# A change to a kernel

A Trainium2 kernel in raw Bass. Each change is traced through the code before it is run; then its result is given, and at the end why.

## The inputs

From the reference program:

~~~python
kernel_name = 'mk_decoder_preln_d1_seqx_r8_3b52e6'
~~~

The reference program's inputs, by name, type and shape:

~~~text
x: float32 [16, 64, 256]
ctx_512: float32 [16, 64, 64]
L0_attn_wq_codes: float32 [256, 2048]
L0_attn_wq_scales: float32 [8, 2048]
L0_attn_bq: float32 [2048]
L0_attn_wk_codes: float32 [256, 2048]
L0_attn_wk_scales: float32 [8, 2048]
L0_attn_bk: float32 [2048]
L0_attn_wv_codes: float32 [256, 2048]
L0_attn_wv_scales: float32 [8, 2048]
L0_attn_bv: float32 [2048]
L0_attn_wo_codes: float32 [2048, 256]
L0_attn_wo_scales: float32 [64, 256]
L0_attn_bo: float32 [256]
L0_xattn_Wq: float32 [2048, 256]
L0_xattn_w_kc_q: float32 [16, 128, 192]
L0_xattn_w_kc_kv: float32 [16, 128, 64]
L0_xattn_W_qr: float32 [16, 192, 64]
L0_xattn_W_kr: float32 [16, 64, 64]
L0_xattn_Wo: float32 [256, 2048]
L0_ffn_Wg: float32 [16, 256]
L0_ffn_W1: float32 [16, 176, 256]
L0_ffn_W3: float32 [16, 176, 256]
L0_ffn_W2: float32 [16, 256, 176]
L0_ffn_Ws1: float32 [352, 256]
L0_ffn_Ws3: float32 [352, 256]
L0_ffn_Ws2: float32 [256, 352]
~~~

## The kernel

This version passes the check below. Parts that the changes do not touch are left out, as marked.

~~~python
from contextlib import ExitStack
import concourse.bass as bass
from concourse import mybir
F = mybir.dt.float32
R = mybir.dt.float32r
ALU = mybir.AluOpType
ACT = mybir.ActivationFunctionType
AX = mybir.AxisListType.X
NT = 8
NH = 16
NU = 18
INV_SQRT_D = 128.0 ** -0.5
NE = 16
NB = 47
CAP = 1024
SPARE = NE * CAP
ROW = 258
EW_E = 2432
# ... lines 19 to 25 stand in the diff
          (0, 1, 0, 2, 0, 1, 1),
          (0, 1, 0, 2, 0, 1, 2)),)
REST = 3, 7, 9, 11, 13
# ... lines 29 to 37 left out
        done += 1
def routing(n):
    t0, some = GROUPS[n]
# ... lines 41 to 78 stand in the diff
    yield [("block_turn", 0), ("block_turn", 1)]
    for s in range(NB + 2):
        step = []
# ... lines 82 to 93 left out
        if 2 <= s and BEFORE + s - 2 < NE:
            step += [("expert", BEFORE + s - 2)]
        yield step
def cross_order(g, fill, plan):
# ... lines 98 to 116 stand in the diff
    yield ("context",)
    for i in range(4):
        yield from [("v", 0, i), ("v_out", 0, i)]
    for c in range(8):
        if c == 0:
            yield ("weights_qk", 1)
        if c == 0:
            yield from [("scores", 0), ("warm", 20), ("exp", 0), ("qk", 1, 0), ("probs", 0)]
            yield from [("qk", 1, 1), ("qk", 1, 2), ("qk", 1, 3)]
        elif c < 7:
            yield from [("scores", c), ("qk", c + 1, 0), ("exp", c), ("qk", c + 1, 1), ("probs", c)]
            yield from [("qk", c + 1, 2), ("qk", c + 1, 3)]
# ... lines 129 to 131 left out
        if c < 3:
            yield ("weights_vo", c + 1)
        if c < 2:
            yield from [("load_w", c + 2), ("weights_qk", c + 2)]
        for i in range(6):
# ... lines 137 to 140 left out
            elif 1 < i < 5 and c < 7:
                yield from [("values", c, i - 1), ("v", c + 1, i - 1), ("v_out", c + 1, i - 1)]
            elif 1 <= i < 5:
                yield from [("values", c, i - 1), ("query_weights", 3 + i)]
            if i >= 2:
                yield ("outs", c, i - 2)
        if c == 0:
            yield ("context_turn",)
# ... lines 149 to 157 stand in the diff
        if c >= 4:
            yield from [("clear", 2 * c - 8), ("clear", 2 * c - 7)]
    yield ("load13",)
# ... lines 161 to 167 stand in the diff
    yield from cross_order(0, latent_order(1), PLANS[0])
    yield from [("load2",)] + [("expert_in", i) for i in range(EARLY)] + [("pad",), ("split2",)]
    yield from second_half()
# ... lines 171 to 176 left out
class Engine:
    def __init__(self, eng):
        self.eng, self.seen = eng, {}
    def wait_ge(self, sem, n):
        if n > self.seen.get(sem.name, 0):
            self.eng.wait_ge(sem, n)
            self.seen[sem.name] = n
class Banks:
    def __init__(self, ap, sem):
        self.ap = [ap[:, 512 * b:512 * b + 512] for b in range(8)]
        self.full = [sem(f"bank{b}_full") for b in range(8)]
        self.drained = [sem(f"bank{b}_drained") for b in range(8)]
        self.turn, self.slot = [0] * 8, {}
    def place(self, b, *name):
        self.turn[b] += 1
        self.slot[name] = b, self.turn[b]
        return self.ap[b], self.turn[b] - 1
    def of(self, *name):
        return self.ap[self.slot[name][0]]
# ... lines 196 to 198 left out
    def emptied(self, *name):
        b, n = self.slot[name]
        return self.drained[b], n
    def drain(self, *name):
        return self.drained[self.slot[name][0]]
# ... lines 204 to 209 left out
def program(nc, x, codes, scl, woc, wos, bq, bk, bv, bo, tabs, cks, tri, plan, empty, kvc, wqr, wkr, kckv, wot,
            wqx, kcq, wg, w13, w2, ex, out):
    with ExitStack() as ctx:
# ... lines 213 to 225 left out
        xs = keep("xs", [128, NT, 256])
# ... lines 227 to 233 left out
        sm = keep("sm", [128, 1024])
# ... lines 235 to 243 left out
        bst = keep("bst", [128, 4, 8])
        half = keep("half", [128, 1])
        eps = keep("eps", [128, 1])
        rst = keep("rst", [128, 4])
# ... lines 248 to 250 left out
        xh = keep("xh", [128, 4, 256])
# ... lines 252 to 265 left out
        def beside(name, shape, dt=F):
            size = 4
            for d in shape[1:]:
                size *= d
            places[0] += (size + 31) // 32 * 32
            assert places[0] <= slot(4)
            return at(name, places[0] - (size + 31) // 32 * 32, shape, dt)
        u32, i32 = mybir.dt.uint32, mybir.dt.int32
        sm2 = beside("sm2", [128, 1024])
        gTl = [beside(f"gTl{i}", [128, 384], R) for i in range(2)]
        oh, prod = beside("oh", [128, 4, 4, 16]), beside("prod", [128, 4, 4, 16])
        ex_l, sc, mk2 = beside("ex_l", [128, 4, 16]), beside("sc", [128, 4, 16]), beside("mk2", [128, 4, 16])
        gm, gv, gi = beside("gm", [128, 4, 8]), beside("gv", [128, 4, 8]), beside("gi", [128, 4, 8], u32)
        tv, ti = beside("tv", [128, 4, 8]), beside("ti", [128, 4, 8], u32)
        gif, tif = beside("gif", [128, 4, 2]), beside("tif", [128, 4, 4])
        gsel, gneg = beside("gsel", [128, 4, 2, 4]), beside("gneg", [128, 4, 4])
        g4, rsel = beside("g4", [128, 4]), beside("rsel", [128, 4, 4])
# ... lines 283 to 289 stand in the diff
        w13r = at("w13r", slot(6) + 22272, [128, 2, 704])
        EW = at("EW", E0, [128, NE * EW_E], R)
        exr = [at(f"exr{i}", slot(EXPERT_AT[i]) + 4 * 1216, [128, 1216]) for i in range(NE)]
# ... lines 293 to 334 left out
        ring = [kv_at]
# ... lines 336 to 359 left out
        ps = Banks(psum, sem)
# ... lines 361 to 368 left out
        d_ex = [sem(f"expert{i}_in") for i in range(NE)]
# ... lines 370 to 376 left out
        s_bn, s_mv, s_var, s_rstd, s_xh, s_xT_hi = (sem(n) for n in ("bn", "mean_var", "var_eps", "rstd", "xhat",
# ... lines 378 to 387 left out
        s_less, s_top, s_cum, s_dst = sem("route_less"), sem("route_top"), sem("choices_before"), sem("return_rows")
        s_copies, s_mask, s_disp, s_meta, s_pos, s_table = (sem(n) for n in ("copies", "mask", "dispatch", "meta",
                                                                             "positions", "table"))
        s_rows, s_ex_hi, s_ex_pool, s_ex_dve = sem("row_numbers"), sem("ex_hi"), sem("ex_by_pool"), sem("ex_by_dve")
        s_bsl, s_bx_hi, s_bt_hi, s_yb, s_one = (sem(n) for n in ("bsilu", "bx_hi", "bt_hi", "y_block", "one"))
        s_shared, s_sum4 = sem("shared"), sem("sum4")
        s_sl, s_sl2, s_gt_hi, s_down, s_y = sem("silu"), sem("silu2"), sem("gt_hi"), sem("down"), sem("y")
        def wqk(hq, h):
            return (s_wqk_dve, 1 + (h >= 2)) if hq == 0 else (s_wqk_dve, 3) if hq == 1 else (s_wqk_pool, hq - 1)
        def wv(hq):
            return (s_wv_dve, 1) if hq == 0 else (s_wv_pool, hq)
# ... lines 399 to 405 stand in the diff
            ring = [0, 0, (0, 1, 4, 5)]
            def take(*name):
                b = ring[2][ring[0] % len(ring[2])]
                ring[0] += 1
                if b >= 6:
                    te.wait_ge(s_x2, 8)
                ap, n = ps.place(b, *name)
                te.wait_ge(ps.drained[b], n)
                return b, ap
            def warm(n):
# ... lines 416 to 418 left out
            def norm_turn(s, t):
                b, ap = take("xT", s, t)
                te.wait_ge(s_ident, 1)
                te.wait_ge(s_xh, 8 * s + t + 1)
                pe.transpose(ap[:, 0:128], xh[:, t % 4, 0:128], ident[:, :])
                pe.transpose(ap[:, 128:256], xh[:, t % 4, 128:256], ident[:, :]).then_inc(ps.full[b], 1)
            def qk(c, h):
# ... lines 426 to 429 left out
                for m in range(2):
# ... lines 431 to 437 left out
                    mm.then_inc(ps.full[b], 1)
# ... lines 439 to 450 left out
            def scores(c):
# ... lines 452 to 454 left out
                sides = [ps.place(2 + n, "s", c, n) for n in range(2)]
# ... lines 456 to 505 left out
            def bias():
# ... lines 507 to 515 left out
            def query_key_blocks():
# ... lines 517 to 524 left out
            def out_blocks():
                for q in range(4):
# ... lines 527 to 533 left out
                    mm.then_inc(ps.full[b], 1)
            def query_weights(m):
                for h in (2 * m, 2 * m + 1):
# ... lines 537 to 542 left out
                    mm.then_inc(ps.full[b], 1)
            def rotate(g, j):
# ... lines 545 to 550 left out
                for half_, (b, ap) in enumerate(both):
# ... lines 552 to 557 left out
                    mm.then_inc(ps.full[b], 1)
            def latent(g, hp):
                q, pair = divmod(hp, 2)
                j0 = 3 * q + pair
                b, ap = take("lat", g, hp)
# ... lines 563 to 574 left out
                mm.then_inc(ps.full[b], 1)
            def cross_scores(t):
# ... lines 577 to 586 stand in the diff
                        mm = pe.matmul(sides[n][0][64 * q:64 * q + 64, col:col + 128],
# ... lines 588 to 594 stand in the diff
                    te.wait_ge(s_cp, 2 * t + n + 1)
                    for k in range(4):
                        mm = pe.transpose(ap[:, 128 * k:128 * k + 128],
                                          sm_of(t)[:, 512 * n + 128 * k:512 * n + 128 * k + 128], ident[:, :])
                    mm.then_inc(ps.full[b], 1)
            def cross_values(t):
                for q in range(2):
                    b, ap = take("cv", t, q)
                    te.wait_ge(*ps.emptied("ct", t, 0))
                    te.wait_ge(*ps.emptied("ct", t, 1))
                    pe.matmul(ap, kv2[:, 2 * t + q, :], PX[:, q, :, :].rearrange("p h s -> p (h s)"),
                              start=True, stop=True).then_inc(ps.full[b], 1)
            def cross_out(t):
                b, ap = take("co", t)
                te.wait_ge(*ps.emptied("cv", t, 0))
                te.wait_ge(*ps.emptied("cv", t, 1))
                te.wait_ge(*ps.emptied("fb", 3))
                for hp in range(8):
# ... lines 613 to 619 stand in the diff
                te.wait_ge(s_gate, 2)
                for t in range(t0, t0 + some):
                    te.wait_ge(*ps.emptied("xT", 2, t))
                    k = 0
                    for kt in range(2):
                        for w, xp in ((wgh, xTh), (wgh, xTl), (wgl, xTh)):
                            mm = pe.matmul(ap[:, 16 * (t - t0):16 * (t - t0) + 16], xp[:, kt, 128 * t:128 * t + 128],
                                           w[:, kt, 0:16], start=(k == 0), stop=(k == 5))
# ... lines 628 to 662 stand in the diff
                        mm = pe.matmul(ap[:, 0:256], gp[t % 2][:, 128 * c:128 * c + 128], w[:, c, :],
                                       start=(k == 0), stop=(k == 8))
                        k += 1
                mm.then_inc(ps.full[b], 1)
            def rank(n):
                t0, some = GROUPS[n]
                b, ap = take("rank", n)
# ... lines 670 to 672 left out
                ones = one[:, :].to_broadcast([128, 128])
# ... lines 674 to 679 left out
                mm.then_inc(ps.full[b], 1)
            def table(part):
                if part == 1:
# ... lines 683 to 687 left out
                    mm.then_inc(ps.full[b], 1)
            def block_turn(b):
                ap, free = ps.place(b % 2, "bx", b)
                te.wait_ge(ps.drained[b % 2], free)
                te.wait_ge(d_xg[b % 8], 16 * (b // 8 + 1))
                pe.transpose(ap[:, 0:128], xg[b % 8][:, 0:128], ident[:, :])
                pe.transpose(ap[:, 128:256], xg[b % 8][:, 128:256], ident[:, :]).then_inc(ps.full[b % 2], 1)
            weights = {}
            def block_hidden(b):
                ap, free = ps.place(2 + b % 2, "bh", b)
                te.wait_ge(ps.drained[2 + b % 2], free)
                te.wait_ge(*ps.emptied("table"))
# ... lines 700 to 705 left out
                for kt in range(2):
                    for xp, o in ((xgh, 0), (xgl, 0), (xgh, 1216)):
                        mm = pe.matmul(ap[:, 0:352], xp[b % 2][:, 128 * kt:128 * kt + 128],
                                       EW[:, bass.ds(weights[b] + (o + 352 * kt), 352)], start=(k == 0), stop=(k == 5))
                        k += 1
                mm.then_inc(ps.full[2 + b % 2], 1)
            def block_back(b):
                ap, free = ps.place(4 + b % 2, "bt", b)
                te.wait_ge(ps.drained[4 + b % 2], free)
# ... lines 715 to 717 left out
                pe.transpose(ap[0:64, 128:256], bgg[b % 2][:, 128:192], ident[:, :]).then_inc(ps.full[4 + b % 2], 1)
            def block_down(b):
                ap, free = ps.place(6 + b % 2, "by", b)
                te.wait_ge(ps.drained[6 + b % 2], free)
                te.wait_ge(*ps.emptied("bt", b))
                hi, lo = bth[b % 2], btl[b % 2]
                w = weights[b]
                pe.matmul(ap[:, 0:256], hi[:, 0:128], EW[:, bass.ds(w + 704, 256)], start=True, stop=False)
# ... lines 726 to 732 stand in the diff
                    "query_key_blocks": query_key_blocks, "out_blocks": out_blocks,
                    "query_weights": query_weights, "rotate": rotate, "latent": latent,
                    "cross_scores": cross_scores, "cross_turn": cross_turn, "cross_values": cross_values,
                    "cross_out": cross_out, "pad": pad, "widen": widen, "logits": logits, "hidden": hidden,
                    "turn_hidden": turn_hidden, "down": down, "rank": rank, "table": table,
                    "block_turn": block_turn, "block_hidden": block_hidden, "block_back": block_back,
                    "block_down": block_down}
            for name, *where in ORDER:
                if name in part:
                    part[name](*where)
        def scalar_program():
# ... lines 744 to 750 left out
            def norm_turn(s, t):
# ... lines 752 to 758 left out
            def qk(c, h):
# ... lines 760 to 763 left out
                sc_.wait_ge(*ps.filled("qk", c, h, 0))
                act(qT[:, h, :], ps.of("qk", c, h, 0), ACT.Identity,
                    bias=bqs[:, i:i + 1]).then_inc(ps.drain("qk", c, h, 0), 1)
                if h < 3:
                    sc_.wait_ge(*ps.filled("qk", c, h, 1))
                    act(kT[:, h, :], ps.of("qk", c, h, 1), ACT.Identity,
                        bias=bks[:, i:i + 1]).then_inc(ps.drain("qk", c, h, 1), 1)
            def v_out(c, i):
                if i % 2 == 0:
# ... lines 773 to 775 left out
                    act(V[:, i, :], ps.of("v", c, i), ACT.Copy).then_inc(ps.drain("v", c, i), 1)
# ... lines 777 to 799 left out
            def query_key_blocks():
# ... lines 801 to 822 left out
            def cross_exp(t):
# ... lines 824 to 827 left out
            def cross_turn(t):
# ... lines 829 to 836 left out
            def cross_values(t):
# ... lines 838 to 855 left out
            def copies(t):
# ... lines 857 to 862 left out
            def expert(i):
# ... lines 864 to 870 left out
            def hidden(t):
# ... lines 872 to 876 left out
            def turn_hidden(t):
# ... lines 878 to 896 left out
            def block_down(b):
# ... lines 898 to 900 left out
                act(yb[b % 4][:, :], ps.of("by", b)[:, 0:256], ACT.Copy,
                    scale=xg[b % 8][:, 257:258]).then_inc(ps.drain("by", b), 1)
            part = {"norm_turn": norm_turn, "qk": qk, "v_out": v_out, "exp": exp, "turn": turn, "values": values,
# ... lines 904 to 909 left out
            for name, *where in ORDER:
                if name in part:
                    part[name](*where)
        def vector_program():
            ve = Engine(nc.vector)
            tt_, ts_, red = nc.vector.tensor_tensor, nc.vector.tensor_scalar, nc.vector.tensor_reduce
            copy, stt = nc.vector.tensor_copy, nc.vector.scalar_tensor_tensor
            def norm(s, tiles):
                k = 8 * s + 1
                for t in tiles:
                    if s == 0:
                        ve.wait_ge(d_x[t // 4], 16)
                    elif s == 1:
# ... lines 923 to 925 left out
                    nc.vector.bn_stats(bst[:, t % 4, 0:6], xs[:, t, :]).then_inc(s_bn, 1)
                for t in tiles:
                    ve.wait_ge(s_bn, k + t)
                    nc.vector.bn_aggr(bst[:, t % 4, 6:8], bst[:, t % 4, 0:6]).then_inc(s_mv, 1)
                for t in tiles:
# ... lines 931 to 936 stand in the diff
                    if t >= 4:
                        ve.wait_ge(*ps.filled("xT", s, t - 4))
                    elif s > 0:
# ... lines 940 to 947 stand in the diff
                    f32(xTh[:, :, 128 * t:128 * t + 128]), ALU.subtract).then_inc(ps.drain("xT", s, t), 1)
            def weights_qk(hq):
# ... lines 950 to 954 left out
                for i in range(n):
                    lo, hi = 512 // n * i, 512 // n * (i + 1)
                    tt_(W[:, :, 0:2, 512 * hq + lo:512 * hq + hi], raw[hq % 2][:, :, 0:2, lo:hi],
                        sclB[:, :, 0:2, lo:hi], ALU.mult).then_inc(s_wqk_dve, 1)
            def weights_vo(hq):
# ... lines 960 to 963 left out
                tt_(W[:, :, 2:3, 0:512], raw[0][:, :, 2:3, :], sclB[:, :, 2:3, :], ALU.mult).then_inc(s_wv_dve, 1)
                ve.wait_ge(d_wor, 80)
                tt_(wo[:, 0:4, :], wor[:, :, :], wob[:, :, :], ALU.mult).then_inc(s_wo_dve, 1)
            def qk(c, h):
                if h == 3:
# ... lines 969 to 972 left out
                    ve.wait_ge(*ps.filled("qk", c, h, 1))
                    ts_(kT[:, h, :], ps.of("qk", c, h, 1), bks[:, i:i + 1], None,
                        ALU.add).then_inc(ps.drain("qk", c, h, 1), 1)
            def v_out(c, i):
                if i % 2 == 1:
# ... lines 978 to 980 left out
                    copy(V[:, i, :], ps.of("v", c, i)).then_inc(ps.drain("v", c, i), 1)
            def less_max(k, to, *name):
                for n in range(2):
# ... lines 984 to 988 left out
                    tt_(m3, s3, m.unsqueeze(2).to_broadcast([128, 8, 64]),
                        ALU.subtract).then_inc(ps.drain(*name, n), 1)
# ... lines 991 to 1003 left out
            def probs(c):
                m3 = b3(sm[:, :], 64)
                for n in range(2):
# ... lines 1007 to 1011 left out
                    for q in range(1 if c == 7 else 2):
                        lo, hi = 64 * q, 64 * q + 64
# ... lines 1014 to 1020 left out
            def bias():
# ... lines 1022 to 1027 left out
            def rows(g):
                ve.wait_ge(s_outs, 16 * g + 16)
                ve.wait_ge(s_xb, 1)
                for i in range(4):
                    tt_(xs[:, 4 * g + i, :], ps.ap[6 + i // 2][:, 256 * (i % 2):256 * (i % 2) + 256],
                        xs[:, 4 * g + i, :], ALU.add).then_inc(s_x2, 1)
            def query_weights(m):
                for h in (2 * m, 2 * m + 1):
                    ve.wait_ge(s_aw_hi, h + 1)
                    tt_(Al[:, :, :, 96 * h:96 * h + 96],
                        ps.of("aw", h)[:, 0:384].rearrange("p (k a d) -> p k a d", k=2, a=2),
                        f32(Ah[:, :, :, 96 * h:96 * h + 96]), ALU.subtract).then_inc(ps.drain("aw", h), 1)
            def rotate(g, j):
                k = 12 * g + j
                lo, hi = ps.of("rot", g, j, 0), ps.of("rot", g, j, 1)
# ... lines 1043 to 1053 left out
                times(1, hi).then_inc(s_tt, 1)
# ... lines 1055 to 1059 left out
                times(2, hi).then_inc(ps.drain("rot", g, j, 1), 1)
                times(3, lo).then_inc(ps.drain("rot", g, j, 0), 1)
# ... lines 1062 to 1068 left out
            def gate():
                ve.wait_ge(d_gate, 16)
                copy(wgh[:, :, :], wgr[:, :, :]).then_inc(s_gate, 1)
                ve.wait_ge(s_gate, 1)
                tt_(wgl[:, :, :], wgr[:, :, :], f32(wgh[:, :, :]), ALU.subtract).then_inc(s_gate, 1)
            def cross_scores(t):
# ... lines 1075 to 1083 stand in the diff
                less_max(16 + 2 * t, sm_of(t), "cs", t)
            def cross_norm(t, n):
                inverse_sums(16 + 2 * t, n, sm_of(t))
                m3 = b3(sm_of(t)[:, 512 * n:512 * n + 512], 64)
                tt_(m3, m3, rs[:, 8 * n:8 * n + 8].unsqueeze(2).to_broadcast([128, 8, 64]),
                    ALU.mult).then_inc(s_cp, 1)
            def cross_out(t):
                ve.wait_ge(*ps.filled("co", t))
                tt_(xs[:, t, :], ps.of("co", t)[:, 0:256], xs[:, t, :], ALU.add).then_inc(ps.drain("co", t), 1)
            def pad():
# ... lines 1094 to 1097 left out
                nc.vector.memset(one[:, :], 1.0).then_inc(s_one, 1)
                nc.vector.memset(cum[:, 0, :], 0.0).then_inc(s_cum, 1)
                ve.wait_ge(d_tri, 16)
            def route(n, part):
# ... lines 1102 to 1105 left out
                if part == 0:
                    src = b3(ps.of("lg", n)[:, 0:16 * some], 16)
                    ve.wait_ge(*ps.filled("lg", n))
                    red(g4[:, a], src, AX, ALU.max).then_inc(s_less, 1)
                    ve.wait_ge(s_less, n + 1)
                    tt_(ex_l[:, a, :], src, wide(g4[:, a], 16), ALU.subtract).then_inc(ps.drain("lg", n), 1)
                if part == 1:
                    ve.wait_ge(s_rexp, n + 1)
                    red(g4[:, a], ex_l[:, a, :], AX, ALU.add).then_inc(s_route, 1)
                    ve.wait_ge(s_route, r + 1)
                    nc.vector.reciprocal(g4[:, a], g4[:, a]).then_inc(s_route, 1)
                    ve.wait_ge(s_route, r + 2)
                    tt_(sc[:, a, :], ex_l[:, a, :], wide(g4[:, a], 16), ALU.mult).then_inc(s_route, 1)
# ... lines 1119 to 1136 left out
                    tt_(mk2[:, a, :].rearrange("p t (g e) -> p t g e", e=4),
                        sc[:, a, :].rearrange("p t (g e) -> p t g e", e=4),
                        gneg[:, a, :].unsqueeze(3).to_broadcast([128, some, 4, 4]), ALU.add).then_inc(s_route, 1)
                if part == 2:
# ... lines 1141 to 1147 left out
                    copy(tif[:, a, :], ti[:, a, 0:4]).then_inc(s_route, 1)
                    ve.wait_ge(s_route, r + 9)
                    four = [128, some, 4, 16]
                    tt_(oh[:, a, :, :], count16.unsqueeze(1).unsqueeze(1).to_broadcast(four),
                        tif[:, a, :].unsqueeze(3).to_broadcast(four), ALU.is_equal).then_inc(s_route, 1)
# ... lines 1153 to 1159 left out
            def dispatch(n):
# ... lines 1161 to 1168 left out
                copy(xe[:, i0:i0 + some, :, 256:257].bitcast(i32),
                     b3(dst_id[:, 4 * t0:4 * (t0 + some)], 4).unsqueeze(3)).then_inc(s_meta, 1)
                copy(xe[:, i0:i0 + some, :, 257:258], tv[:, a, 0:4].unsqueeze(3)).then_inc(s_meta, 1)
                ve.wait_ge(*ps.filled("rank", n))
                tt_(prod[:, a, :, :], oh[:, a, :, :],
                    b3(ps.of("rank", n)[:, 0:16 * some], 16).unsqueeze(2).to_broadcast(four),
                    ALU.mult).then_inc(s_disp, 1)
                if t0 + some == NT:
                    copy(tab2[:, 0:16], ps.of("rank", n)[:, 64:80]).then_inc(ps.drain("rank", n), 1)
                ve.wait_ge(s_disp, 2 * n + 1)
                op = red(rsel[:, a, :], prod[:, a, :, :], AX, ALU.add)
                op.then_inc(s_disp, 1)
                ve.wait_ge(s_disp, 2 * n + 2)
# ... lines 1182 to 1188 stand in the diff
                    copy(rowi[0:1, :, :].rearrange("p k b -> p (k b)"),
                         ps.of("table")[0:1, 0:128]).then_inc(ps.drain("table"), 1)
                    return
# ... lines 1192 to 1194 left out
                ve.wait_ge(*ps.emptied("rank", 3))
                tt_(b3(some, 8), tab2[:, 0:16].unsqueeze(2).to_broadcast([128, 16, 8]),
                    thr.unsqueeze(1).to_broadcast([128, 16, 8]), ALU.is_gt).then_inc(s_table, 1)
# ... lines 1198 to 1200 left out
                tt_(b3(pairs, 16), nb.unsqueeze(1).to_broadcast([128, 16, 16]), tris[:, :, :],
                    ALU.mult).then_inc(s_table, 1)
# ... lines 1203 to 1206 left out
                ts_(upto, before, bcol, None, ALU.is_le).then_inc(s_table, 1)
                ve.wait_ge(s_table, 6)
                red(e1, upto, AX, ALU.add).then_inc(s_table, 1)
                tt_(by_start, upto, before, ALU.mult).then_inc(s_table, 1)
                tt_(by_step, upto, step_w, ALU.mult).then_inc(s_table, 1)
# ... lines 1212 to 1215 left out
                stt(out=a, in0=e1, scalar=8.0, in1=bcol, op0=ALU.mult, op1=ALU.add).then_inc(s_table, 1)
                ve.wait_ge(s_table, 13)
                tt_(a, a, start, ALU.subtract).then_inc(s_table, 1)
                ve.wait_ge(s_table, 14)
                ts_(a, a, 128.0, -float(CAP + SPARE), ALU.mult, ALU.add).then_inc(s_table, 1)
                ve.wait_ge(s_table, 15)
                tt_(a, a, ok, ALU.mult).then_inc(s_table, 1)
                ve.wait_ge(s_table, 16)
                ts_(rowf[:, 0:1], a, float(SPARE), None, ALU.add).then_inc(s_rows, 1)
                for i in range(2):
                    nc.vector.memset(bgg[i][:, 176:192], 0.0).then_inc(s_pad, 1)
            def expert(i):
# ... lines 1228 to 1231 left out
                tt_(EW[:, o + 1216:o + 2432], exr[i][:, :], f32(EW[:, o:o + 1216]), ALU.subtract).then_inc(s_ex_dve, 1)
            def mix(t):
                for u in range(2):
# ... lines 1235 to 1237 left out
                    stt(out=part_, in0=part_, scalar=1.0, in1=b[:, 0:176], op0=ALU.add,
                        op1=ALU.mult).then_inc(s_sl2, 1)
                    ve.wait_ge(s_sl2, 2 * t + u + 1)
                    if t >= 2:
                        ve.wait_ge(*ps.filled("gt", t - 2))
                    stt(out=gg[t % 2][:, 176 * u:176 * u + 176], in0=part_, scalar=0.5, in1=b[:, 176:352],
                        op0=ALU.mult, op1=ALU.mult).then_inc(ps.drain("h", t, u), 1)
            def turn_low(t):
                ve.wait_ge(s_gt_hi, t + 1)
                tt_(gTl[t % 2][:, :], ps.of("gt", t)[:, 0:384], f32(gTh[t % 2][:, :]),
                    ALU.subtract).then_inc(ps.drain("gt", t), 1)
            def add_shared(t):
                ve.wait_ge(*ps.filled("y", t))
                tt_(xs[:, t, :], ps.of("y", t)[:, 0:256], xs[:, t, :], ALU.add).then_inc(ps.drain("y", t), 1)
            def block_turn(b):
                ve.wait_ge(s_bx_hi, b + 1)
                tt_(xgl[b % 2][:, :], ps.of("bx", b)[:, 0:256], f32(xgh[b % 2][:, :]),
                    ALU.subtract).then_inc(ps.drain("bx", b), 1)
            def block_hidden(b):
# ... lines 1257 to 1259 left out
                tt_(bgg[b % 2][:, 0:176], bsl[b % 2][:, :], ps.of("bh", b)[:, 176:352],
                    ALU.mult).then_inc(ps.drain("bh", b), 1)
            def block_back(b):
                ve.wait_ge(s_bt_hi, b + 1)
                src, hi = ps.of("bt", b), bth[b % 2]
                tt_(btl[b % 2][:, :], src[:, 0:128], f32(hi[:, 0:128]), ALU.subtract)
                tt_(hi[64:128, 128:256], src[0:64, 128:256], f32(hi[0:64, 128:256]), ALU.subtract).then_inc(ps.drain("bt", b), 1)
            def finish():
                for t in range(NT):
                    ve.wait_ge(*ps.emptied("y", t))
                    ve.wait_ge(d_yv[t], 16)
                    tt_(yv[t][:, 0:2, :], yv[t][:, 0:2, :], yv[t][:, 2:4, :], ALU.add).then_inc(s_sum4, 1)
                    ve.wait_ge(s_sum4, 2 * t + 1)
# ... lines 1273 to 1279 stand in the diff
                    "dispatch": dispatch, "table": table, "expert": expert, "mix": mix, "turn_low": turn_low,
                    "add_shared": add_shared, "block_turn": block_turn,
                    "block_hidden": block_hidden, "block_back": block_back, "finish": finish}
            for name, *where in ORDER:
                if name in part:
                    part[name](*where)
        def gpsimd_program():
# ... lines 1287 to 1296 left out
            def norm(s, tiles):
                po.wait_ge(s_half, 1)
                for t in tiles:
                    po.wait_ge(s_var, 8 * s + t + 1)
                    tt_(rst[:, t % 4:t % 4 + 1], bst[:, t % 4, 7:8], half[:, :], ALU.pow).then_inc(s_rstd, 1)
            def context():
# ... lines 1303 to 1311 left out
                for q in range(2):
                    lo, hi = 64 * q, 64 * q + 64
                    tt_(kv2[lo:hi, :, lo:hi], kvt[lo:hi, :, :], kvu[lo:hi, :, :], ALU.add).then_inc(s_kv2, 1)
                    po.wait_ge(s_kv2, q + 1)
            def weights_qk(hq):
# ... lines 1317 to 1320 left out
                tt_(W[:, :, 0:2, 512 * hq:512 * hq + 512], raw[hq % 2][:, :, 0:2, :], sclB[:, :, 0:2, :],
                    ALU.mult).then_inc(s_wqk_pool, 1)
            def weights_vo(hq):
# ... lines 1324 to 1340 left out
            def bias():
# ... lines 1342 to 1363 left out
            def expert(i):
# ... lines 1365 to 1384 left out
            part = {"norm": norm, "context": context, "weights_qk": weights_qk, "weights_vo": weights_vo,
# ... lines 1386 to 1390 left out
        def sync_program():
# ... lines 1392 to 1412 left out
            def query_key_blocks():
# ... lines 1414 to 1475 left out
            part = {"load_w": load_w, "query_key_blocks": query_key_blocks, "out_blocks": out_blocks,
# ... lines 1477 to 1486 left out
def constants():
    import numpy as np
    f = np.float32
    def table(length, dim):
        inv = (f(1.0) / np.power(f(10000.0), np.arange(0, dim, 2, dtype=f) / f(dim))).astype(f)
        a = np.arange(length, dtype=f)[:, None] * inv[None, :]
        return np.repeat(np.sin(a).astype(f), 2, axis=-1), np.repeat(np.cos(a).astype(f), 2, axis=-1)
# ... lines 1494 to 1523 left out
def layout(i):
# ... lines 1525 to 1543 left out
    for hp in range(8):
        for a in range(2):
            h = 2 * hp + a
            wkr[64 * a:64 * a + 64, hp, 64 * a:64 * a + 64] = kr[h].T
            for kk in range(2):
                j = 3 * (hp // 2) + hp % 2 + kk
                lo, hi = max(96 * h, 128 * j), min(96 * h + 96, 128 * j + 128)
# ... lines 1551 to 1594 left out
~~~

## The check

Each version is built for the chip and then run in the instruction-level simulator with its race detector on. The run must end, and the outputs must be finite and agree with the reference within bounds. A version can fail by a data race, a semaphore race, a deadlock, NaN or inf, wrong values, a read of memory that it has not written, or a refusal by the build. The simulator fills memory that was never written with NaN and refuses most reads of bytes that still belong to an earlier tile.

## Change 1, to the kernel above

~~~diff
--- before.py
+++ after.py
@@ -19,7 +19,7 @@
 EXPERT_AT = (0, 4, 5, 12, 13, 1, 15, 9, 10, 3, 2, 14, 11, 8, 6, 7)
 EARLY = 5
 BEFORE = 9
-BY_POOL = (0, 1, 2, 3, 7, 8, 10, 12, 14)
+BY_POOL = (0, 1, 2, 3, 4, 5, 6, 7, 8, 10, 12, 14)
 GROUPS = ((0, 4), (4, 2), (6, 1), (7, 1))
 PLANS = (((0, 0, 0, 2, 0, 3, 0),
           (0, 0, 0, 2, 0, 2, 1),
@@ -41,38 +41,47 @@
     return ([("logits", n)] + [("route", n, k) for k in range(3)] + [("rank", n), ("dispatch", n)]
             + [("scatter", t) for t in range(t0, t0 + some)])
 def second_half():
-    first, pair = routing(0), routing(1)
-    beside = {4: ([("copies", 0), ("copies", 1), ("expert", 0)] + first[:2], first[2:3] + [("expert", 1)]),
-              5: ([("copies", 2), ("copies", 3)] + first[3:6], first[6:] + [("expert", 2), ("expert", 3)]),
-              6: ([("copies", 4)], pair[:2]),
-              7: ([("copies", 5)] + pair[2:], routing(2)[:1])}
-    yield from [("cross_scores", 4), ("cross_exp", 4), ("cross_scores", 5)]
+    yield from [("cross_turn", 3), ("cross_scores", 4), ("cross_exp", 4), ("cross_values", 3), ("expert", 0),
+                ("cross_norm", 4, 0), ("cross_norm", 4, 1), ("cross_scores", 5), ("cross_exp", 5)]
+    yield from [("copies", 0), ("copies", 1), ("copies", 2)]
+    r0, r1, r2 = (routing(n) for n in range(3))
+    late = {4: r0[0:2] + [("copies", 3), ("expert", 1), ("expert", 2)] + r0[2:3],
+            5: r0[3:4] + [("expert", 3)] + r0[4:5],
+            6: r0[7:8] + r1[0:2] + [("hidden", 0), ("copies", 4), ("expert", 4)] + r1[2:3] + [("mix", 0)] + r0[8:],
+            7: r1[3:5] + r2[0:1] + [("hidden", 1)]}
+    early = {6: r0[5:7]}
     for t in range(4, 8):
-        yield from [("cross_norm", t, 0), ("cross_norm", t, 1), ("cross_turn", t)]
+        yield from [("cross_turn", t), ("cross_out", t - 1), ("norm", 2, (t - 1,))]
         if t < 7:
-            yield ("cross_exp", t + 1)
+            yield ("cross_norm", t + 1, 0)
+        else:
+            yield r1[3]
+        yield ("center", 2, (t - 1,))
+        if t < 7:
+            yield ("cross_norm", t + 1, 1)
+        yield from early.get(t, [])
         yield ("cross_values", t)
         if t < 6:
-            yield ("cross_scores", t + 2)
-        if t > 4:
-            yield ("norm_turn", 2, t - 1)
-        yield from beside[t][0]
-        yield from [("cross_out", t), ("norm", 2, (t,))]
-        yield from beside[t][1]
+            yield from [("cross_scores", t + 2), ("cross_exp", t + 2)]
+        elif t == 6:
+            yield ("widen",)
+        yield ("norm_turn", 2, t - 1)
+        yield from [w for w in late[t] if t < 7 or w != r1[3]]
+    yield from [("cross_out", 7), ("norm", 2, (7,))]
 def last_routes():
-    six, seven = routing(2), routing(3)
-    yield from [("widen",), ("hidden", 0), ("copies", 6)] + six[1:2] + [("norm_turn", 2, 7), ("mix", 0)]
-    yield from seven[:1] + [("copies", 7)] + six[2:3] + [("turn_hidden", 0), ("turn_low", 0)] + seven[1:2]
-    yield from [("hidden", 1)] + six[3:5] + seven[2:3] + six[5:] + seven[3:5] + [("mix", 1)] + seven[5:]
-    yield from [("table", 0), ("down", 0), ("add_shared", 0)]
-    for t in range(2, 8):
-        yield from [("hidden", t), ("turn_hidden", t - 1), ("turn_low", t - 1), ("mix", t)]
-        if t == 2:
+    r1, r2, r3 = (routing(n) for n in (1, 2, 3))
+    yield from r1[5:6] + r2[1:3] + [("copies", 5), ("center", 2, (7,)), ("turn_hidden", 0), ("turn_low", 0)] + r1[6:]
+    yield from r2[3:4] + [("mix", 1), ("norm_turn", 2, 7)] + r3[0:2] + [("copies", 6), ("hidden", 2), ("down", 0)]
+    yield from r2[4:6] + r3[2:3] + r2[6:] + [("copies", 7), ("turn_hidden", 1), ("mix", 2), ("turn_low", 1)]
+    yield from [("add_shared", 0), ("hidden", 3)] + r3[3:4] + [("down", 1)] + r3[4:6] + r3[6:]
+    yield from [("table", 0), ("turn_hidden", 2), ("mix", 3), ("turn_low", 2), ("add_shared", 1)]
+    for t in range(4, 8):
+        yield from [("hidden", t), ("down", t - 2)]
+        if t == 4:
             yield ("table", 1)
-        yield from [("down", t - 1), ("add_shared", t - 1)]
-        if t > 2:
-            yield ("expert", t + 1)
-    yield from [("turn_hidden", 7), ("turn_low", 7), ("down", 7), ("add_shared", 7)]
+        yield from [("turn_hidden", t - 1), ("mix", t), ("turn_low", t - 1), ("add_shared", t - 2)]
+        yield ("expert", t + 1)
+    yield from [("down", 6), ("turn_hidden", 7), ("turn_low", 7), ("add_shared", 6), ("down", 7), ("add_shared", 7)]
 def block_order():
     yield [("fetch", b) for b in range(4)]
     yield [("expert_in", BEFORE)]
@@ -98,19 +107,23 @@
     last = None
     for t in range(4 * g, 4 * g + 4):
         k = plan[t % 4]
+        if t % 4 == 3:
+            yield ("norm_turn", 2, last)
         for n, parts in enumerate(([("cross_scores", t)], [("cross_exp", t)], [("cross_norm", t, 0)],
                                    [("cross_norm", t, 1)],
                                    [("cross_turn", t)] + ([("norm_turn", 2, last)] if last is not None else []),
-                                   [("cross_values", t)], [("cross_out", t), ("norm", 2, (t,))])):
+                                   [("cross_values", t)],
+                                   [("cross_out", t), ("norm", 2, (t,)), ("center", 2, (t,))])):
+            if t % 4 == 3 and n > 3:
+                break
             yield from parts
             for _ in range(k[n]):
                 yield from next(fill, [])
         last = t
     for rest in fill:
         yield from rest
-    yield ("norm_turn", 2, last)
 def stage_order():
-    yield from [("norm", 0, (0, 1, 2, 3)), ("warm", 30)]
+    yield from [("norm", 0, (0, 1, 2, 3)), ("center", 0, (0, 1, 2, 3)), ("warm", 30)]
     yield from [("norm_turn", 0, t) for t in range(4)]
     yield from [("warm", 30), ("weights_qk", 0), ("weights_vo", 0), ("load_w", 1)]
     yield from [("qk", 0, h) for h in range(4)]
@@ -149,9 +162,10 @@
         if c in (1, 2):
             yield from [("norm_turn", 0, 2 * c + 2), ("norm_turn", 0, 2 * c + 3)]
         if c < 2:
-            yield ("norm", 0, (2 * c + 4, 2 * c + 5))
+            yield from [("norm", 0, (2 * c + 4, 2 * c + 5)), ("center", 0, (2 * c + 4, 2 * c + 5))]
         if c == 3:
-            yield from [("bias",), ("rows", 0), ("norm", 1, (0, 1, 2, 3)), ("query_key_blocks",)]
+            yield from [("bias",), ("rows", 0), ("norm", 1, (0, 1, 2, 3)), ("center", 1, (0, 1, 2, 3)),
+                        ("query_key_blocks",)]
         if c == 4:
             yield from [("norm_turn", 1, t) for t in range(4)]
             yield ("out_blocks",)
@@ -161,7 +175,7 @@
     for k, step in enumerate(latent_order(0)):
         yield from step
         if k == REST[0]:
-            yield from [("rows", 1), ("norm", 1, (4, 5, 6, 7))]
+            yield from [("rows", 1), ("norm", 1, (4, 5, 6, 7)), ("center", 1, (4, 5, 6, 7))]
         if k in REST[1:]:
             yield ("norm_turn", 1, 4 + REST.index(k, 1) - 1)
     yield from [("gate",), ("split13",)]
@@ -283,7 +297,7 @@
         posi = beside("posi", [128, NT, 4], i32)
         mask, cum = beside("mask", [128, NT, 16]), beside("cum", [128, NT + 1, 16])
         tab1, tab2 = beside("tab1", [128, 256]), beside("tab2", [128, 128])
-        one = beside("one", [128, 1])
+        one, spent = beside("one", [128, 1]), beside("spent", [128, 4])
         xe = at("xe", slot(6), [128, 4, 4, ROW])
         w13h = at("w13h", slot(6) + 16640, [128, 2, 704], R)
         w13l = at("w13l", slot(6) + 22272, [128, 2, 704], R)
@@ -399,7 +413,7 @@
         def wo_(hq):
             return (s_wo_dve, 1) if hq == 0 else (s_wo_pool, hq)
         def sm_of(t):
-            return sm2 if t >= 4 and t % 2 else sm
+            return sm2 if t in (4, 6) else sm
         def tensor_program():
             te = Engine(nc.tensor)
             pe = nc.tensor
@@ -577,10 +591,9 @@
                 g, i = divmod(t, 4)
                 te.wait_ge(*ps.emptied("lat", g, 7))
                 te.wait_ge(*ps.emptied("kv", 3))
-                b = 2 + (2 * (t % 2) if t >= 4 else 0)
-                sides = [ps.place(b + n, "cs", t, n) for n in range(2)]
+                sides = [ps.place(2 + n, "cs", t, n) for n in range(2)]
                 for n in range(2):
-                    te.wait_ge(ps.drained[b + n], sides[n][1])
+                    te.wait_ge(ps.drained[2 + n], sides[n][1])
                 for hp in range(8):
                     n, col = hp // 4, 128 * (hp % 4)
                     for q in range(2):
@@ -588,7 +601,7 @@
                                        qP[g][:, hp, 128 * i + 64 * q:128 * i + 64 * q + 64], kv1[:, 2 * t + q, :],
                                        start=True, stop=True)
                     if hp % 4 == 3:
-                        mm.then_inc(ps.full[b + n], 1)
+                        mm.then_inc(ps.full[2 + n], 1)
             def cross_turn(t):
                 for n in range(2):
                     b, ap = take("ct", t, n)
@@ -613,7 +626,7 @@
                     mm = pe.matmul(ap[:, 0:256], CT[:, hp, :], Fb[:, hp, :], start=(hp == 0), stop=(hp == 7))
                 mm.then_inc(ps.full[b], 1)
             def pad():
-                ring[2] = (0, 1, 6, 7)
+                ring[2] = (0, 1, 4, 5, 6, 7)
             def logits(n):
                 t0, some = GROUPS[n]
                 b, ap = take("lg", n)
@@ -628,35 +641,30 @@
                             k += 1
                 mm.then_inc(ps.full[b], 1)
             def widen():
-                ring[2] = (6, 7)
+                ring[2] = (0, 1, 4, 5, 2, 3, 6, 7)
             def hidden(t):
                 te.wait_ge(s_w13, 1)
                 te.wait_ge(*ps.emptied("xT", 2, t))
                 for u in range(2):
-                    ap, free = ps.place(u, "h", t, u)
-                    te.wait_ge(ps.drained[u], free)
+                    b, ap = take("h", t, u)
                     k = 0
                     for kt in range(2):
                         for xp, w in ((xTh, w13h), (xTh, w13l), (xTl, w13h)):
                             mm = pe.matmul(ap[:, 0:352], xp[:, kt, 128 * t:128 * t + 128],
                                            w[:, kt, 352 * u:352 * u + 352], start=(k == 0), stop=(k == 5))
                             k += 1
-                    mm.then_inc(ps.full[u], 1)
+                    mm.then_inc(ps.full[b], 1)
             def turn_hidden(t):
                 te.wait_ge(*ps.emptied("h", t, 1))
                 te.wait_ge(s_pad, 2)
-                b = 2 + t % 2
-                ap, free = ps.place(b, "gt", t)
-                te.wait_ge(ps.drained[b], free)
+                b, ap = take("gt", t)
                 for c in range(3):
                     mm = pe.transpose(ap[:, 128 * c:128 * c + 128], gg[t % 2][:, 128 * c:128 * c + 128], ident[:, :])
                 mm.then_inc(ps.full[b], 1)
             def down(t):
                 te.wait_ge(*ps.emptied("gt", t))
                 te.wait_ge(s_w2, 1)
-                b = 4 + t % 2
-                ap, free = ps.place(b, "y", t)
-                te.wait_ge(ps.drained[b], free)
+                b, ap = take("y", t)
                 k = 0
                 for c in range(3):
                     for gp, w in ((gTh, w2h), (gTh, w2l), (gTl, w2h)):
@@ -726,7 +734,7 @@
                 pe.matmul(ap[:, 0:256], lo[:, :], EW[:, bass.ds(w + 704, 256)], start=False, stop=False)
                 pe.matmul(ap[:, 0:256], hi[:, 0:128], EW[:, bass.ds(w + 1920, 256)], start=False, stop=False)
                 pe.matmul(ap[:, 0:256], hi[:, 128:256], EW[:, bass.ds(w + 960, 256)], start=False, stop=False)
-                pe.matmul(ap[:, 0:256], hi[0:64, 128:256], EW[0:64, bass.ds(w + 2176, 256)], start=False,
+                pe.matmul(ap[:, 0:256], hi[:, 128:256], EW[:, bass.ds(w + 2176, 256)], start=False,
                           stop=True).then_inc(ps.full[6 + b % 2], 1)
             part = {"warm": warm, "norm_turn": norm_turn, "qk": qk, "v": v, "scores": scores, "turn": turn,
                     "values": values, "outs": outs, "context_turn": context_turn, "bias": bias,
@@ -931,6 +939,8 @@
                     ve.wait_ge(s_mv, k + t)
                     ve.wait_ge(s_half, 2)
                     tt_(bst[:, t % 4, 7:8], bst[:, t % 4, 7:8], eps[:, :], ALU.add).then_inc(s_var, 1)
+            def center(s, tiles):
+                k = 8 * s + 1
                 for t in tiles:
                     i = t % 4
                     ve.wait_ge(s_rstd, k + t)
@@ -940,8 +950,9 @@
                         ve.wait_ge(*ps.filled("xT", s - 1, t + 4))
                     if s == 2 and t >= 4:
                         ve.wait_ge(s_copies, t - 3)
-                    ts_(xh[:, i, :], xs[:, t, :], bst[:, i, 6:7], rst[:, i:i + 1], ALU.subtract,
-                        ALU.mult).then_inc(s_xh, 1)
+                    stt(out=xh[:, i, :], in0=xs[:, t, :], scalar=bst[:, i, 6:7],
+                        in1=rst[:, i:i + 1].to_broadcast([128, 256]), op0=ALU.subtract,
+                        op1=ALU.mult).then_inc(s_xh, 1)
             def norm_turn(s, t):
                 ve.wait_ge(s_xT_hi, 8 * s + t + 1)
                 tt_(xTl[:, :, 128 * t:128 * t + 128], b3(ps.of("xT", s, t)[:, 0:256], 128),
@@ -1075,9 +1086,9 @@
                 if t == 0:
                     ve.wait_ge(s_pb, 16)
                     ve.wait_ge(s_pb_pool, 2)
-                elif t <= 4:
+                elif t <= 3:
                     ve.wait_ge(*ps.filled("ct", t - 1, 1))
-                elif t == 5:
+                elif t == 4:
                     ve.wait_ge(*ps.emptied("lat", 1, 7))
                 else:
                     ve.wait_ge(*ps.filled("ct", t - 2, 1))
@@ -1182,7 +1193,7 @@
                 stt(out=posi[:, t0:t0 + some, :], in0=tif[:, a, :], scalar=float(CAP), in1=rsel[:, a, :], op0=ALU.mult,
                     op1=ALU.add).then_inc(s_pos, 1)
                 if t0 + some < NT:
-                    copy(g4[:, 0:1], ps.of("rank", n)[:, 0:1]).then_inc(ps.drain("rank", n), 1)
+                    copy(spent[:, n:n + 1], ps.of("rank", n)[:, 0:1]).then_inc(ps.drain("rank", n), 1)
             def table(part):
                 if part == 1:
                     ve.wait_ge(*ps.filled("table"))
@@ -1273,7 +1284,7 @@
                     tt_(xs[:, t, :], yv[t][:, 0, :], xs[:, t, :], ALU.add).then_inc(s_sum4, 1)
                     ve.wait_ge(s_sum4, 2 * t + 2)
                     tt_(xs[:, t, :], yv[t][:, 1, :], xs[:, t, :], ALU.add).then_inc(s_y, 1)
-            part = {"norm": norm, "norm_turn": norm_turn, "weights_qk": weights_qk, "weights_vo": weights_vo, "qk": qk,
+            part = {"norm": norm, "center": center, "norm_turn": norm_turn, "weights_qk": weights_qk, "weights_vo": weights_vo, "qk": qk,
                     "v_out": v_out, "scores": scores, "probs": probs, "values": values, "bias": bias, "rows": rows,
                     "query_weights": query_weights, "rotate": rotate, "gate": gate, "cross_scores": cross_scores,
                     "cross_norm": cross_norm, "cross_out": cross_out, "pad": pad, "route": route,
~~~

### Trace

1. Hunks in order.
- `BY_POOL` gains 4, 5, 6.
- `second_half` and `last_routes` are reordered, and `center` becomes its own item.
- `cross_order` stops tile 3 after `cross_norm(3,1)` and moves `norm_turn(2,2)` ahead of tile 3.
- `stage_order` places `center` after each `norm`.
- `spent` [128,4] is added.
- `sm_of` gives `sm2` to tiles 4 and 6.
- `cs` uses banks 2 and 3 always; the ring becomes six banks at `pad` and eight at `widen`; `h`, `gt` and `y` use `take`.
- The last `block_down` matmul contracts over 128 rows.
- `center` uses `stt` with a broadcast `in1`.
- The waits in vector `cross_scores` shift, and the rank drain copies into `spent`.

2. Is every item still issued exactly once?
- `routing(0)` has ten entries: 0:2 and 2:3 come at t=4, 3:4 and 4:5 at t=5, 5:7, 7:8 and 8: at t=6.
- `routing(1)` has eight: 0:2 and 2:3 at t=6, `r1[3]` at t=7 (filtered out of `late[7]`), 4:5 there, then 5:6 and 6:.
- `routing(2)` has seven: 0:1, 1:3, 3:4, 4:6, 6:. `routing(3)`: 0:2, 2:3, 3:4, 4:6, 6:.
- Experts 0 to 4 are in `second_half`, 5 to 8 in `last_routes`. `down` and `add_shared` each run 0, 1, 2..5, 6, 7.
- `norm`/`center` cover 0..2, then 3..6, then 7. `norm_turn` on stage 2 covers 0, 1, 2, then 3..6, then 7. Nothing is lost.

3. Do ordered counters survive? `s_route` is waited as `r + 1`, `r + 9`, so parts 1 and 2 of the groups may not interleave. The order is 0.1, 0.2, 1.1, 1.2, 2.1, 2.2, 3.1, 3.2. `s_less` sees part 0 as 0, 1, 2, 3. `s_disp` sees dispatches 0 to 3. `s_xh` sees centers in tile order. `s_cp` sees cross_norm in tile order. The counts agree.

4. Softmax buffers.
- Tile 4 writes `sm2` after `ve.wait_ge(*ps.emptied("lat", 1, 7))`.
- Tile 5 writes `sm`, last used by tile 3, and waits `filled("ct", 3, 1)`; `cross_turn(3)` opens `second_half`.
- Tile 6 waits ct 4 and is issued after `cross_turn(4)`; tile 7 waits ct 5, likewise.
- `cross_exp(t+1)` precedes `cross_norm(t+1,0)` for 5, 6 and 7. No cycle and no overwrite of live scores.

5. The cross pipeline is deeper by one tile: `cross_turn(4)` now precedes `cross_out(3)`. `PX` is read by `cross_values(3)`, already issued before. `CT` is rewritten by `cross_values(4)`, after `cross_out(3)`. The scalar waits at 829 to 855 are left out; order permits any wait on the previous tile's `cv` or `co`.

6. `xh` and `xe` reuse.
- `center(2,4..7)` waits `s_copies` 1, 2, 3, 4. Copies 0 to 2 precede tile 4 and copy 3 is in `late[4]`, before all of these.
- `copies(4)` reuses the `xe` slot of tile 0; `scatter(0)` is in `early[6]`, earlier. `copies(5)` follows scatter 1; 6 and 7 follow scatters 2 and 3.
- Dispatches 1, 2, 3 also follow those scatters. `scatter(4)` and `scatter(5)` come after `copies(5)`; 6 and 7 after their copies.

7. Can the ring deadlock on a held bank?
- With six banks the long hold is rank 0, from `late[5]` to `early[6]`; between lie ct 6 twice and co 5, three takes.
- With eight banks the sequence from t=7 is rank1, lg2, h1, h1, co7, gt0, xT7, lg3, h2, h2, y0, rank2, gt1, h3, h3, y1, rank3, gt2.
- h2 takes the bank of rank1, drained by `dispatch(1)`. y0 and rank2 take h1's, drained by `mix(1)`. rank3 takes h2's first bank, drained by `mix(2)`. The next h4 takes y0's, drained by `add_shared(0)`, and rank2's, drained by `dispatch(2)`.
- At `widen`, cs 7 has already been issued at t=5 and its drain comes in vector `cross_scores(7)`; rank 0 is drained by `early[6]`.
- Banks 6 and 7 carry `te.wait_ge(s_x2, 8)`, met by `rows(1)`. Every take follows its bank's drain item.

8. The shared expert: `mix(2)` waits `filled("gt", 0)`, issued before. `turn_hidden(t)` follows `mix(t)` in every trip (0, 1, 2, then 3 at t=4, 7 at the end). `turn_hidden(2)` rewrites `gTh[0]` and comes after `down(0)`; at t=7 `turn_hidden(6)` comes after `down(5)`, and 4 was earlier. Each `hidden(t+1)` follows `mix(t)`, so the silu buffer keeps its old turn order.

9. `g4`: groups 1, 2 and 3 are interleaved; a drain copy into column 0 could have touched another group's value. `copy(spent[:, n:n + 1], ...)` has n 0, 1, 2 inside four columns, and nobody reads it. Its 32 padded bytes face `assert places[0] <= slot(4)`; the start of `places` is left out, so the total cannot be formed, and growth is small.

10. `center`: `op0=subtract` with the mean and `op1=mult` with `rst` broadcast gives (x - mean)·rstd, as before. All operands are fp32 SBUF from partition 0, and `s_rstd` is waited. Two SBUF tensor inputs start in the same quadrant, which is the arrangement the Trainium skill's VectorE page asks for. Where `norm` and `center` part, `bst[t%4]` is rewritten only by the norm four tiles later, after that center.

11. `block_down` now reads `hi[:, 128:256]` rows 64:128. These are written by `tt_(hi[64:128, 128:256], src[0:64, 128:256], ...)` before the `bt` drain, which PE waits for. The weights at w+2176 are the low part; `expert` writes `EW[:, o + 1216:o + 2432]` on all partitions. The preceding matmul already uses rows 64:128 at w+960 for lo·hi, so the extra product is lo·lo: finite and tiny, even a refinement.

12. `BY_POOL`: experts 4, 5, 6 move to gpsimd. The gpsimd increment sits in unseen lines 1365 to 1384, and the counting waits at 700 to 705 too. Membership must be tested on both engines from this tuple; nothing printed holds a count of nine. Expert order on both stays ascending. Expert 4 now runs at t=6, before cross attention is over, and writes the first half of slot 13; what else lives there is left out.

13. The loads: `load2`, `pad` and `expert_in` now stand ahead of `cross_turn(3)`. A hidden wait there on something of tile 3 later than scores could matter; those lines are left out. Even if an `expert_in` load waited on co 3, tensor reaches `cross_out(3)` after cv 3 is drained, before needing expert 0.

14. Weighing: no printed line gives a fault. The riskiest new access is rows 64:128 of `bth`, closed by the vector write before the `bt` drain. What remains is hidden aliasing under the earlier `expert(0)` and `expert(4)`, and a hidden wait in `pad`. The forecast is a pass.

Verdict before the run: it passes the check (chance of passing: 77 in 100).

### Result

The version passed the check. It also gave the right result on a Trainium2 chip.

## Why change 1 passed

A near version failed with a data race:

~~~text
RaceCondition: Single-core race (core 0)
WRITE(g4_98) without proper synchronization with prior op WRITE(g4_98) which is DVE instruction #575, but this WRITE is only synchronized with DVE instructions through #573.
Prior Instruction I-8904 : DVE TensorCopy out=[dt.float32@g4_98_set:[[4, 128], [1, 1]]] in=[dt.float32@psum_set+1024:[[4096, 128], [1, 1]]]  update:S[bank2_drained]++1
Current Instruction I-8906 : DVE TensorReduce wait:S[bank3_full]>=18 out=[dt.float32@g4_98_set:[[4, 128], [1, 1]]] in=[dt.float32@psum_set+1536:[[4096, 128], [16, 1], [1, 16]]] op=AluOpType.max axis=AxisListType.X  update:S[route_less]++1
~~~

From that version to this one:

~~~diff
--- before.py
+++ after.py
@@ -298,5 +298,5 @@
         mask, cum = beside("mask", [128, NT, 16]), beside("cum", [128, NT + 1, 16])
         tab1, tab2 = beside("tab1", [128, 256]), beside("tab2", [128, 128])
-        one = beside("one", [128, 1])
+        one, spent = beside("one", [128, 1]), beside("spent", [128, 4])
         xe = at("xe", slot(6), [128, 4, 4, ROW])
         w13h = at("w13h", slot(6) + 16640, [128, 2, 704], R)
@@ -1194,5 +1194,5 @@
                     op1=ALU.add).then_inc(s_pos, 1)
                 if t0 + some < NT:
-                    copy(g4[:, 0:1], ps.of("rank", n)[:, 0:1]).then_inc(ps.drain("rank", n), 1)
+                    copy(spent[:, n:n + 1], ps.of("rank", n)[:, 0:1]).then_inc(ps.drain("rank", n), 1)
             def table(part):
                 if part == 1:
~~~

Every early dispatch ends with a junk copy whose only use is to carry the bank's drain increment. The new order puts `dispatch(1)` (`r1[5:6]`) directly before `route(2,0)` (first item of `r2[1:3]`) on the Vector engine. With the target `g4[:, 0:1]`, the copy and the next group's `red(g4[:, a], src, AX, ALU.max)` write the same column. The reduce waits only for its logits, which are not ordered after the copy.

The near version's message shows this: TensorCopy I-8904 increments `bank2_drained`, then TensorReduce I-8906 waits `bank3_full` and increments `route_less`. Both write `g4`, and synchronization reaches only #573 while the copy is #575. That these are groups 1 and 2 is likely: the ring puts rank 1 and logits 2 next to each other, as banks 2 and 3.

In the passing kernel, `norm(2,(7,))` stood between the two, and its `ve.wait_ge(s_bn, k + t)` on a later Vector instruction covered the copy. Now `copy(spent[:, n:n + 1], ...)` gives each of groups 0, 1 and 2 its own unread column, so no overlap is left to order.

The message supplies the rule: two writes to the same bytes on the Vector engine need synchronization. The VectorE page warns likewise, for read-after-write, that its DRAIN gives no such safety.

The trace in hindsight. Step 9 came closest: it named the shared column and the `spent` line that removes it. It treated the danger as an overwritten value, though, and missed the unordered write pair between `dispatch(1)` and `route(2,0)`. Step 14 then ranked the `bth` rows as the riskiest access.

Step 7 is false in "the sequence from t=7 is rank1": ct 7 twice, co 6, cv 7 twice and xT 6 are taken first. Its bank reuse from rank1 onward recounts correctly.

Steps 5, 9, 11, 12 and 13 leaned on left-out lines: scalar waits, the start of `places`, the weight layout, the expert split and hidden load waits. The pass settles these for the simulator, and the right chip result shows no harm there.

To carry over. When a reordering puts two stages side by side on VectorE, check scratch columns written only to carry a drain increment: a write to a shared column needs a wait or an explicit drain before the next write, even on the same engine, or a column of its own.
